# A change to a kernel

A Trainium2 kernel in raw Bass. Each change is traced through the code before it is run; then its result is given, and at the end why.

## The inputs

The reference program's inputs, by name, type and shape:

~~~text
x: float32 [3125, 256]
src: int32 [100000]
dst: int32 [100000]
edge_attr_3: float32 [100000, 3]
edge_attr_4: float32 [100000, 4]
edge_attr_8: float32 [100000, 8]
edge_weight: float32 [100000]
L0_gnn_W6: float32 [256, 256]
L0_gnn_b6: float32 [256]
L0_gnn_W7: float32 [256, 256]
L0_gnn_b7: float32 [256]
L0_gnn_Wp: float32 [256, 256]
L0_gnn_bp: float32 [256]
L1_gnn_w1_s: float32 [64, 64]
L1_gnn_w1_v: float32 [64, 64]
L1_gnn_wsc_s: float32 [64, 64]
L1_gnn_wsc_v: float32 [64, 64]
L1_gnn_w2_s: float32 [128, 64]
L1_gnn_w2_v: float32 [128, 64]
L1_gnn_fc_w1: float32 [8, 64]
L1_gnn_fc_w2: float32 [64, 64]
L1_gnn_fc_w3: float32 [64, 256]
L1_gnn_g_s: float32 [64]
L1_gnn_g_v: float32 [64]
L2_gnn_W: float32 [256, 256]
L2_gnn_a_src: float32 [8, 32]
L2_gnn_a_dst: float32 [8, 32]
L2_gnn_edge_W: float32 [256, 3]
L2_gnn_edge_b: float32 [256]
L2_gnn_bias: float32 [256]
L3_gnn_W: float32 [256, 256]
L3_gnn_b: float32 [256]
~~~

## The kernel

This version passes the check below. Parts that the changes do not touch are left out, as marked.

~~~python
from contextlib import ExitStack
import numpy as np
import concourse.bass as bass
from concourse import mybir
F32, I32, BF16 = mybir.dt.float32, mybir.dt.int32, mybir.dt.bfloat16
ALU, ACT, AX = mybir.AluOpType, mybir.ActivationFunctionType, mybir.AxisListType
def up(n, m):
    return -(-n // m) * m
P = 128
N, E, D = 3125, 100000, 256
NB = -(-N // P)
NPAD = NB * P
LAST = N - (NB - 1) * P
BJ = 16
EJ = up(-(-E // P), BJ)
EF = E - (P - 1) * EJ
PADS = EJ - EF
SUB = 32
NBD = NPAD // SUB
H, HD = 8, 32
MUL = 64
NCD = up((E + (P - 1) * -(-N // SUB)) // P, 16)
GS = 2
NUS = up((E + (GS * P - 1) * NB) // (GS * P), 16)
NCS = NUS * GS
RD, RS = 8, 16
D_IDX, D_DL, D_W, D_EA, D_ONE, D_DL32 = 0, 1, 2, 3, 6, 7
S_IDX, S_SL, S_SH, S_EA = 0, 1, 2, 6
TW = D + H
BIG = float(2.0 ** 100)
EPS0, EPS1 = 1e-12, 1e-5
class Signal:
    def __init__(self, sem):
        self.s, self.base = sem, 0
    def n(self, k):
        return self.base + k
    def over(self, k):
        self.base += k
class Slots:
    def __init__(self, sems):
        self.sems, self.base = sems, [0] * len(sems)
    def s(self, c, ring):
        return self.sems[c % ring]
    def n(self, c, ring):
        return self.base[c % ring] + 16 * (c // ring + 1)
    def over(self, items, ring):
        for c in range(items):
            self.base[c % ring] += 16
class Numbers:
    def __init__(self, eng, regs, row, top):
        self.eng, self.regs, self.row, self.top, self.first = eng, regs, row, top, None
    def at(self, i):
        if self.first != i // 16:
            self.first = i // 16
            self.eng.load(self.regs, self.row[0:1, self.first * 16:self.first * 16 + 16])
        return self.eng.snap(self.regs[i % 16], min_val=0, max_val=self.top)
def program(nc, t, out):
    with ExitStack() as ctx:
        v, a, pe, g, sp = nc.vector, nc.scalar, nc.tensor, nc.gpsimd, nc.sync
        known = {}
        def signal(name):
            if name not in known:
                known[name] = Signal(ctx.enter_context(nc.semaphore(name)))
            return known[name]
        def again(old, count):
            new = Signal(old.s)
            new.over(old.base + count)
            return new
        def slots(name, n):
            return Slots([ctx.enter_context(nc.semaphore(f"{name}{k}")) for k in range(n)])
        def dram(name, shape, dt=F32):
            return nc.dram_tensor(name, shape, dt, kind="Internal").ap()
        def sb(name, width, dt=F32, parts=P):
            return ctx.enter_context(nc.sbuf_tensor(name, [parts, width], dt))[:, :]
        ps = [ctx.enter_context(nc.psum_tensor(f"bank{i}", [P, 512], F32))[:, :] for i in range(8)]
# ... lines 76 to 84 left out
        JD, JS = up(NCD, P) // P, up(NUS, P) // P
        b32_dram, blk_d_dram = dram("b32_dram", (P, JD), I32), dram("blk_d_dram", (P, JD), I32)
        blk_s_dram = dram("blk_s_dram", (P, JS), I32)
        ident, iota = sb("ident", P), sb("iota", P)
        lane = sb("lane", 1)
        rec_d = sb("rec_d_sb", NCD * RD)
        big = sb("big", max(NCS * RS, NCD * H + NB * TW))
# ... lines 92 to 98 left out
        ring = sb("ring", 6100)
        wts = sb("wts", 2432)
        small = sb("small", 800)
        x3 = x.rearrange("p (b k) -> p b k", b=NB)
        recd3 = rec_d.rearrange("p (c r) -> p c r", r=RD)
        recd3i = rec_d.bitcast(I32).rearrange("p (c r) -> p c r", r=RD)
        def cut(buf, at, n, *dims):
            r = buf[:, at:at + n]
            if len(dims) == 2:
                r = r.rearrange("p (a b) -> p a b", a=dims[0])
            if len(dims) == 3:
                r = r.rearrange("p (a b c) -> p a b c", a=dims[0], b=dims[1])
            return r
        def lanes(col, n, k):
            return col.rearrange("p (n o) -> p n o", o=1).to_broadcast([col.shape[0], n, k])
        def rows(row, n, k):
            return row.rearrange("p (o k) -> p o k", o=1).to_broadcast([row.shape[0], n, k])
        def two(name):
            return t[name].rearrange("(k p) n -> p k n", p=P)
        def everywhere(name, n):
            return t[name].rearrange("(o n) -> o n", o=1).to_broadcast([P, n])
        def by_rank(table):
            rows_in = table.shape[0] - PADS
            return table[0:rows_in].rearrange("(p c) r -> p (c r)", p=P)
        v_step, a_step = signal("vector_step"), signal("scalar_step")
        def then_v(ins):
            ins.then_inc(v_step.s, 1)
            v_step.over(1)
            v.wait_ge(v_step.s, v_step.n(0))
        def then_a(ins):
            ins.then_inc(a_step.s, 1)
            a_step.over(1)
            a.wait_ge(a_step.s, a_step.n(0))
        met = signal("engines_met")
        def meet():
            for eng in (v, a, pe, g):
                eng.drain().then_inc(met.s, 1)
            for eng in (v, a, pe, g, sp):
                eng.wait_ge(met.s, met.n(4))
            met.over(4)
        def registers(eng, name):
            return [eng.alloc_register(f"{name}{i}") for i in range(16)]
# ... lines 141 to 150 left out
        picks_done, bcast_used = signal("picks_done"), signal("bcast_used")
        rows_ready, fields_staged = signal("rows_ready"), signal("fields_staged")
        bcast_in = slots("bcast_in", 2)
        numbers_ready, numbers_out, numbers_in = signal("numbers_ready"), signal("numbers_out"), signal("numbers_in")
        scattered_s, scattered_d, deg_kept = signal("scattered_s"), signal("scattered_d"), signal("degrees_kept")
        src_i = idx_s[:, 0:EJ]
        at = [0]
        def take(width, dt=F32):
            r = big[:, at[0]:at[0] + width]
            at[0] += width
            assert at[0] <= big.shape[1]
            return r.bitcast(dt) if dt != F32 else r
        dst_i, w_raw = take(EJ, I32), take(EJ)
        key_f = [take(EJ) for _ in range(2)]
        key_lo = [take(EJ // 2, BF16) for _ in range(2)]
        key_hi = [take(EJ // 2, BF16) for _ in range(2)]
        LW, HW = BJ * P // 2, (BJ * NB + 1) // 2
        WW = (BJ * 3 * NB + 1) // 2
        hot_lo = [take(LW, BF16).rearrange("p (j k) -> p j k", j=BJ) for _ in range(2)]
        hot_hi = [take(HW, BF16)[:, 0:BJ * NB].rearrange("p (j k) -> p j k", j=BJ) for _ in range(2)]
        hot_w = [take(WW, BF16)[:, 0:BJ * 3 * NB].rearrange("p (j s k) -> p j s k", j=BJ, s=3) for _ in range(2)]
        cnt_lo = [take(LW, BF16).rearrange("p (j k) -> p j k", j=BJ) for _ in range(2)]
        cnt_hi = [take(HW, BF16)[:, 0:BJ * NB].rearrange("p (j k) -> p j k", j=BJ) for _ in range(2)]
        snap = [take((BJ + 1) * NB).rearrange("p (j k) -> p j k", j=BJ + 1) for _ in range(2)]
        row_of = [take(EJ, I32) for _ in range(2)]
        QUARTERS = 4
        EH = EJ // QUARTERS
# ... lines 178 to 186 left out
        tmp_i = turned_key[0][:, 0:EJ].bitcast(I32)
        o += 7 * P
        picked_rows = ring[:, o:o + BJ * NB].rearrange("p (j k) -> p j k", j=BJ)
        o += BJ * NB
        earlier = ring[:, o:o + 2 * BJ]
        o += 2 * BJ
        place, place_lo, place_hi = (ring[:, o + k * BJ:o + (k + 1) * BJ] for k in range(3))
        place_i, place_j = (ring[:, o + (3 + k) * BJ:o + (4 + k) * BJ].bitcast(I32) for k in range(2))
        o += 5 * BJ
        ends_s, ends_d = ring[:, o:o + NB], ring[:, o + NB:o + NB + NBD]
        o += NB + NBD
        zeros, pad_lane = ring[:, o:o + 1], ring[:, o + 1:o + 2]
        assert o + 3 <= ring.shape[1]
        HT = BJ // 2
        lane_hot = [cut(wts, k * HT * P, HT * P, HT, P) for k in range(2)]
        lower, left = wts[:, 2 * HT * P:2 * HT * P + P], wts[:, 0:EJ]
        ident_b = wts[:, 2 * HT * P + P:2 * HT * P + P + P // 2].bitcast(BF16)
        hot_bank = [ps[bank].bitcast(BF16) for bank in (1, 7)]
        ones, before, before32 = small[:, 0:P], small[:, P:2 * P], small[:, 2 * P:3 * P]
        iota_b = small[:, 3 * P:3 * P + P // 2].bitcast(BF16)
        o = 3 * P + P // 2
        nodes, start = small[:, o:o + NB], small[:, o + NB:o + 2 * NB]
        o += 2 * NB
        units, firsts = small[:, o:o + NBD], small[:, o + NBD:o + 2 * NBD]
        units_i = small[:, o + 2 * NBD:o + 3 * NBD].bitcast(I32)
        assert o + 3 * NBD <= small.shape[1]
        pad_s, pad_d = sl_s[:, 0:NCS], norm[:, 0:NCD]
        counted = ring[:, 0:JD * NBD]
        number_s, number_d = deg_d[:, 0:JS], deg_d[:, JS:JS + JD]
        bucket_of, bucket_i = ring[:, 1000:1000 + JD], ring[:, 1100:1100 + JD].bitcast(I32)
        bucket_i32, block_i = ring[:, 1200:1200 + JD].bitcast(I32), ring[:, 1300:1300 + JD].bitcast(I32)
        DIN = 9600
        NBATCH = EJ // BJ
        def prepare_pool():
            g.iota(iota, [[1, P]], base=0, channel_multiplier=0,
                   allow_small_or_imprecise_dtypes=True).then_inc(made.s, 1)
            g.iota(lane, [[0, 1]], base=0, channel_multiplier=1,
                   allow_small_or_imprecise_dtypes=True).then_inc(made.s, 1)
            g.memset(pad_s, 0.0).then_inc(made.s, 1)
# ... lines 226 to 229 left out
            g.memset(pad_d.rearrange("p (c r) -> p c r", r=RD)[:, :, D_DL32], -1.0).then_inc(made.s, 1)
            g.iota(number_s, [[1, JS]], base=0, channel_multiplier=JS,
                   allow_small_or_imprecise_dtypes=True).then_inc(number_made.s, 1)
            g.iota(number_d, [[1, JD]], base=0, channel_multiplier=JD,
                   allow_small_or_imprecise_dtypes=True).then_inc(number_made.s, 1)
            g.wait_ge(prefilled.s, 32)
            g.wait_ge(attrs_staged.s, 4 * QUARTERS)
            g.wait_ge(fields_staged.s, 1)
            for k, (stage, table, landed) in enumerate(((stage_s, rec_s_dram, scattered_s),
                                                        (stage_d, rec_d_dram, scattered_d))):
                for j in range(EJ):
                    if j % BJ == 0:
                        g.wait_ge(rows_ready.s, k * NBATCH + j // BJ + 1)
                    g.indirect_dma_start(
                        out=table, out_offset=bass.IndirectOffsetOnAxis(ap=row_of[k][:, j:j + 1], axis=0),
                        in_=stage[:, j, :], in_offset=None).then_inc(landed.s, 16)
        def lane_rows(name, j0, nj):
            inner = 1 if len(t[name].shape) == 1 else t[name].shape[1]
            flat = t[name] if inner == 1 else t[name].rearrange("e k -> (e k)")
            whole = flat[0:127 * EJ * inner].rearrange("(p n) -> p n", p=127)[:, j0 * inner:(j0 + nj) * inner]
            last = flat[127 * EJ * inner:E * inner].rearrange("(p n) -> p n", p=1)
            parts = [(0, whole[0:112]), (112, whole[112:127])]
            if j0 < EF:
                parts.append((127, last[:, j0 * inner:min(j0 + nj, EF) * inner]))
            return parts
        def load_lanes(buf, name, j0, nj, landed):
            for p0, part in lane_rows(name, j0, nj):
                sp.dma_start(buf[p0:p0 + part.shape[0], 0:part.shape[1]], part).then_inc(landed.s, 16)
        def prepare_sync():
# ... lines 259 to 263 left out
            sp.dma_start(rec_d_dram[0:P * NCD].rearrange("(p n c) r -> p n (c r)", p=P, n=RD),
                         rows(pad_d, RD, NCD)).then_inc(prefilled.s, 16)
            sp.dma_start(rec_s_dram[0:P * NCS].rearrange("(p n c) r -> p n (c r)", p=P, n=RS),
                         rows(pad_s, RS, NCS)).then_inc(prefilled.s, 16)
            for part in range(QUARTERS):
                if part:
# ... lines 270 to 296 left out
        def prepare_scalar():
# ... lines 298 to 300 left out
            for part in range(QUARTERS):
                js = slice(part * EH, (part + 1) * EH)
                landed += 16 * 3 * (3 if part * EH < EF else 2)
                a.wait_ge(attrs_in.s, landed)
                a.copy(stage_s[:, js, S_SH:S_SH + 4], ea4_raw).then_inc(attrs_staged.s, 1)
                a.copy(stage_s[:, js, S_EA:S_EA + 8], ea8_raw).then_inc(attrs_staged.s, 1)
                a.copy(stage_d[:, js, D_EA:D_EA + 3], ea3_raw).then_inc(attrs_staged.s, 1)
                a.copy(stage_d[:, js, D_W], w_raw[:, js]).then_inc(attrs_staged.s, 1)
            for k in range(2):
                for b in range(NBATCH):
                    at_b = k * NBATCH + b
                    for half in range(2):
                        a.wait_ge(lanes_turned.s, 2 * at_b + half + 1)
                        if at_b >= 1:
                            a.wait_ge(picks_done.s, 2 * (at_b - 1) + half + 1)
                        a.copy(lane_hot[half].rearrange("p j e -> p (j e)"), hot_bank[half]).then_inc(lanes_hot.s, 1)
                    a.wait_ge(prefix_done.s, at_b + 1)
                    if at_b >= 2:
# ... lines 319 to 321 left out
        def count_tensor(k, b):
            at_b = k * NBATCH + b
            pe.wait_ge(counted_hot.s, at_b + 1)
            for q in range(BJ):
                ins = pe.matmul(ps[0][:, k * NB:(k + 1) * NB], cnt_lo[at_b % 2][:, q, :], cnt_hi[at_b % 2][:, q, :],
                                start=(b == 0 and q == 0), stop=(b == NBATCH - 1 and q == BJ - 1))
            ins.then_inc(counted_used.s, 1)
        def start_tensor(k):
            pe.wait_ge(totals.s, k + 1)
            pe.matmul(ps[0][:, 4 * NB:5 * NB], before32 if k else before, nodes, start=True, stop=True)
            if k == 0:
                pe.matmul(ps[0][:, 5 * NB:6 * NB], ones, nodes, start=True, stop=True).then_inc(offsets_in.s, 1)
            else:
                pe.matmul(ps[0][:, 5 * NB:9 * NB], ones, firsts[:, 0:4 * NB], start=True, stop=True
                          ).then_inc(offsets_in.s, 1)
            pe.wait_ge(start_ready.s, k + 1)
        def rank_tensor(k, b):
            at_b, nk = k * NBATCH + b, BJ + 1
            pe.wait_ge(ranked_hot.s, at_b + 1)
            for half in range(2):
                if at_b >= 1:
                    pe.wait_ge(lanes_hot.s, 2 * (at_b - 1) + half + 1)
                for q in range(HT):
                    ins = pe.transpose(hot_bank[half][:, q * P:(q + 1) * P], hot_lo[at_b % 2][:, half * HT + q, :],
                                       ident_b)
                ins.then_inc(lanes_turned.s, 1)
# ... lines 348 to 350 left out
            bank = ps[2 + at_b % 2]
            pe.matmul(bank[:, 0:nk * NB].rearrange("p (j k) -> p j k", j=nk), ident, rows(carry, nk, NB),
                      start=True, stop=False)
            for q in range(BJ):
                ins = pe.matmul(bank[:, (q + 1) * NB:nk * NB].rearrange("p (j k) -> p j k", j=BJ - q),
                                hot_lo[at_b % 2][:, q, :], rows(hot_hi[at_b % 2][:, q, :], BJ - q, NB),
                                start=False, stop=(q == BJ - 1))
            ins.then_inc(prefix_done.s, 1)
            for q in range(BJ):
                pe.matmul(ps[6][:, k * P:k * P + 3 * NB], hot_lo[at_b % 2][:, q, :],
                          hot_w[at_b % 2][:, q].rearrange("p s k -> p (s k)"),
                          start=(b == 0 and q == 0), stop=(b == NBATCH - 1 and q == BJ - 1))
        def pick_tensor(k, b):
            at_b = k * NBATCH + b
            pe.wait_ge(prefix_kept.s, at_b + 1)
            if at_b >= 2:
                pe.wait_ge(rows_ready.s, at_b - 1)
            for half in range(2):
                pe.wait_ge(lanes_hot.s, 2 * at_b + half + 1)
                for q in range(half * HT, (half + 1) * HT):
                    ins = pe.matmul(ps[4 + at_b % 2][:, q * NB:(q + 1) * NB], lane_hot[half][:, q - half * HT, :],
                                    snap[at_b % 2][:, q, :], start=True, stop=True)
                ins.then_inc(picks_done.s, 1)
        def prepare_tensor():
            for k in range(2):
                pe.wait_ge(keys_ready.s, k + 1)
                for q in range(7):
                    width = min(P, EJ - q * P)
                    ins = pe.transpose(ps[2 + 2 * k + q // 4][0:width, (q % 4) * P:(q % 4 + 1) * P],
                                       key_f[k][:, q * P:q * P + width], ident)
                ins.then_inc(key_turned.s, 1)
            for b in range(NBATCH):
                count_tensor(0, b)
            start_tensor(0)
            pe.wait_ge(key_kept.s, 2)
            for b in range(NBATCH):
                rank_tensor(0, b)
                count_tensor(1, b)
                pick_tensor(0, b)
            start_tensor(1)
            for b in range(NBATCH):
                rank_tensor(1, b)
                pick_tensor(1, b)
        def field(out_f, key, shift, mask):
            then_v(v.tensor_scalar(tmp_i, key, shift, mask, ALU.logical_shift_right, ALU.bitwise_and))
            then_v(v.tensor_copy(out_f, tmp_i))
        def count_vector(k, b):
            js, at_b = slice(b * BJ, (b + 1) * BJ), k * NBATCH + b
            if at_b >= 2:
                v.wait_ge(counted_used.s, at_b - 1)
            v.tensor_tensor(cnt_lo[at_b % 2], rows(iota_b, BJ, P), lanes(key_lo[k][:, js], BJ, P), ALU.is_equal)
            v.tensor_tensor(cnt_hi[at_b % 2], rows(iota_b[:, 0:NB], BJ, NB), lanes(key_hi[k][:, js], BJ, NB),
                            ALU.is_equal).then_inc(counted_hot.s, 1)
        def start_vector(k, unit, ends):
            parts = 4 if k else 1
            nb = NB * parts
            v.wait_ge(counted_used.s, (k + 1) * NBATCH)
            if k:
                v.wait_ge(prefix_done.s, NBATCH)
            then_v(v.tensor_copy(nodes, ps[0][:, k * NB:(k + 1) * NB]))
            if k:
                then_v(v.memset(firsts, 0.0))
                for q in range(4):
                    v.tensor_copy(firsts[q * SUB:(q + 1) * SUB, q * NB:(q + 1) * NB], nodes[q * SUB:(q + 1) * SUB, :])
            v.drain().then_inc(totals.s, 1)
            v.wait_ge(offsets_in.s, k + 1)
            held = ps[0][:, 5 * NB:(5 + parts) * NB].rearrange("p (q b) -> p b q", q=parts)
            u_i = units_i[:, 0:nb].rearrange("p (b q) -> p b q", q=parts)
            then_v(v.tensor_scalar(u_i, held, float(unit - 1), None, ALU.add))
            then_v(v.tensor_scalar(units_i[:, 0:nb], units_i[:, 0:nb], unit.bit_length() - 1, None,
                                   ALU.logical_shift_right))
            then_v(v.tensor_copy(units[:, 0:nb], units_i[:, 0:nb]))
            then_v(v.tensor_tensor_scan(ends, units[:, 0:nb], zeros.to_broadcast([P, nb]), 0.0, ALU.add, ALU.add))
            then_v(v.tensor_tensor(firsts[:, 0:nb], ends, units[:, 0:nb], ALU.subtract))
            first3 = firsts[:, 0:nb].rearrange("p (b q) -> p b q", q=parts)
            for q in range(parts):
                lo, hi = (q * SUB, (q + 1) * SUB) if k else (0, P)
                ins = v.tensor_scalar(start[lo:hi, :], first3[lo:hi, :, q], float(unit), None, ALU.mult)
            then_v(ins)
            v.tensor_tensor(start, start, ps[0][:, 4 * NB:5 * NB], ALU.add).then_inc(start_ready.s, 1)
        def rank_vector(k, b):
            js, at_b = slice(b * BJ, (b + 1) * BJ), k * NBATCH + b
            if at_b >= 2:
                v.wait_ge(picks_done.s, 2 * (at_b - 1))
            v.tensor_tensor(hot_lo[at_b % 2], rows(iota_b, BJ, P), lanes(key_lo[k][:, js], BJ, P), ALU.is_equal)
            then_v(v.tensor_tensor(hot_hi[at_b % 2], rows(iota_b[:, 0:NB], BJ, NB), lanes(key_hi[k][:, js], BJ, NB),
                                   ALU.is_equal))
            v.tensor_tensor(hot_w[at_b % 2], hot_hi[at_b % 2].rearrange("p j (o k) -> p j o k", o=1)
                            .to_broadcast([P, BJ, 3, NB]),
                            w_part[:, :, js].rearrange("p s (j o) -> p j s o", o=1).to_broadcast([P, BJ, 3, NB]),
                            ALU.mult).then_inc(ranked_hot.s, 1)
            v.wait_ge(bcast_in.s(at_b, 2), bcast_in.n(at_b, 2))
            for q in range(BJ):
                at_q = (at_b % 2) * BJ + q
                ins = v.scalar_tensor_tensor(out=bcast[at_b % 2][:, q, :], in0=bcast[at_b % 2][:, q, :],
                                             scalar=key_f[k][:, b * BJ + q:b * BJ + q + 1], in1=lower,
                                             op0=ALU.is_equal, op1=ALU.mult, accum_out=earlier[:, at_q:at_q + 1])
            ins.then_inc(bcast_used.s, 1)
        def rows_vector(k, b, chunks):
            js, at_b = slice(b * BJ, (b + 1) * BJ), k * NBATCH + b
            v.wait_ge(bcast_used.s, at_b + 1)
            v.wait_ge(picks_done.s, 2 * at_b + 2)
            then_v(v.tensor_tensor(picked_rows, hot_hi[at_b % 2],
                                   ps[4 + at_b % 2][:, 0:BJ * NB].rearrange("p (j k) -> p j k", j=BJ), ALU.mult))
            then_v(v.tensor_reduce(place, picked_rows, AX.X, ALU.add))
            then_v(v.tensor_tensor(place, place, earlier[:, (at_b % 2) * BJ:(at_b % 2 + 1) * BJ], ALU.add))
            then_v(v.tensor_copy(place_i, place))
            v.tensor_scalar(place_j, place_i, P - 1, None, ALU.bitwise_and)
            then_v(v.tensor_scalar(place_i, place_i, 7, None, ALU.logical_shift_right))
            v.tensor_copy(place_lo, place_j)
            then_v(v.tensor_copy(place_hi, place_i))
            padded = max(0, EF - b * BJ)
            if padded < BJ:
                n = BJ - padded
                then_v(v.tensor_scalar(place[:, 0:n], iota[:, 0:n], float(P * chunks + b * BJ + padded - EF), pad_lane,
                                       ALU.add, ALU.mult))
                then_v(v.tensor_tensor(place_hi[:, padded:BJ], place_hi[:, padded:BJ], place[:, 0:n], ALU.add))
            v.scalar_tensor_tensor(out=row_of[k][:, js], in0=place_lo, scalar=float(chunks), in1=place_hi,
                                   op0=ALU.mult, op1=ALU.add).then_inc(rows_ready.s, 1)
        def degrees_vector(k, deg):
            then_v(v.tensor_reduce(deg[:, 0:NB], ps[6][:, k * P:k * P + 3 * NB].rearrange("p (s b) -> p b s", s=3),
                                   AX.X, ALU.add))
        def bucket_numbers(nb, j, number, ends, out_i):
            c3 = counted[:, 0:j * nb].rearrange("p (j b) -> p j b", j=j)
            then_v(v.tensor_tensor(c3, rows(ends, j, nb), lanes(number, j, nb), ALU.is_le))
            then_v(v.tensor_reduce(bucket_of[:, 0:j], c3, AX.X, ALU.add))
            return v.tensor_scalar(out_i[:, 0:j], bucket_of[:, 0:j], float(nb - 1), None, ALU.min)
        def prepare_vector():
            for buf in (src_i, dst_i):
                v.memset(buf[:, EF:EJ], 4095)
            v.memset(w_raw[:, EF:EJ], 0.0)
            v.drain().then_inc(consts.s, 1)
            v.memset(stage_s[:, :, 14:16], 0.0)
            v.memset(stage_d[:, :, D_ONE], 1.0)
            v.memset(ones, 1.0)
            then_v(v.memset(zeros, 0.0))
            v.drain().then_inc(consts.s, 1)
            v.wait_ge(made.s, 2)
            v.tensor_scalar(ident, iota, lane[:, 0:1], None, ALU.is_equal)
            v.tensor_scalar(before, iota, lane[:, 0:1], None, ALU.is_gt)
            v.tensor_scalar(lower, iota, lane[:, 0:1], None, ALU.is_lt)
            v.tensor_scalar(pad_lane, lane, float(P - 1), None, ALU.is_equal)
            v.tensor_scalar(ident_b, iota, lane[:, 0:1], None, ALU.is_equal)
            then_v(v.tensor_copy(iota_b, iota))
            ins = v.tensor_copy(before32, before)
            then_v(ins)
            for q in range(3):
                ins = v.memset(before32[q * SUB:(q + 1) * SUB, (q + 1) * SUB:P], 0.0)
            then_v(ins)
            for k, (key, landed) in enumerate(((src_i, src_in), (dst_i, dst_in))):
                v.wait_ge(landed.s, 48)
                v.tensor_copy(key_f[k], key).then_inc(keys_ready.s, 1)
                field(key_lo[k], key, 0, P - 1)
                field(key_hi[k], key, 7, (1 << 20) - 1)
            field(stage_s[:, :, S_SL], src_i, 0, P - 1)
            field(stage_d[:, :, D_DL], dst_i, 0, P - 1)
            field(stage_d[:, :, D_DL32], dst_i, 0, SUB - 1)
            v.tensor_copy(stage_s.bitcast(I32)[:, :, S_IDX], dst_i)
            v.tensor_copy(stage_d.bitcast(I32)[:, :, D_IDX], src_i)
            v.drain().then_inc(fields_staged.s, 1)
            for k in range(2):
                v.wait_ge(key_turned.s, k + 1)
                for q in range(7):
                    width = min(P, EJ - q * P)
                    ins = v.tensor_copy(turned_key[k][0:width, q * P:(q + 1) * P],
                                        ps[2 + 2 * k + q // 4][0:width, (q % 4) * P:(q % 4 + 1) * P])
                ins.then_inc(key_kept.s, 1)
            for b in range(NBATCH):
                count_vector(0, b)
            v.wait_ge(w_in.s, 48)
            then_v(v.tensor_copy(w_part[:, 0, :], w_raw))
            then_v(v.tensor_tensor(left, w_raw, w_part[:, 0, :], ALU.subtract))
            then_v(v.tensor_copy(w_part[:, 1, :], left))
            then_v(v.tensor_tensor(left, left, w_part[:, 1, :], ALU.subtract))
            then_v(v.tensor_copy(w_part[:, 2, :], left))
            start_vector(0, GS * P, ends_s)
            for b in range(NBATCH + 1):
                if b < NBATCH:
                    rank_vector(0, b)
                    count_vector(1, b)
                if b >= 1:
# ... lines 532 to 559 left out
        RW = 16
# ... lines 561 to 577 left out
        NG = NCS // 8
        def mlp_vector():
            v.wait_ge(scattered_s.s, 16 * EJ)
            v.memset(fc_all, 0.0).then_inc(fc_zeroed.s, 1)
            v.wait_ge(fc_in.s, 16 * 18)
            then_v(v.tensor_scalar(fc3, fc3, 0.125, None, ALU.mult))
            v.tensor_scalar(fc3[:, 2 * MUL:3 * MUL], fc3[:, 2 * MUL:3 * MUL], 0.5773502691896258, None,
                            ALU.mult).then_inc(fc_scaled.s, 1)
            v.wait_ge(din_turned.s, 1)
            v.tensor_copy(din_t, ps[4][0:NB, 0:P]).then_inc(din_ready.s, 1)
# ... lines 588 to 616 left out
        def mlp_tensor():
            pe.wait_ge(deg_kept.s, 1)
            pe.wait_ge(fc_scaled.s, 1)
            for n in range(8 * NG + 14):
# ... lines 621 to 646 left out
                if 0 <= c < NCS:
                    i, k = c // 8, c % 8
                    half = slice((k % 2) * MUL, (k % 2) * MUL + MUL)
                    if k == 0:
                        pe.wait_ge(second_act.s, i + 1)
                    if c >= 3:
                        pe.wait_ge(w_kept.s, c - 2)
                    pe.matmul(ps[5 + c % 3][:, 0:D], h2[half, i % 2, (k // 2) * P:(k // 2) * P + P],
                              fc3[half, :], start=True, stop=True).then_inc(third_done.s, 1)
            pe.wait_ge(deg_kept.s, 1)
            pe.wait_ge(second_act.s, NG)
# ... lines 658 to 714 left out
        def root_scalar(buf):
            a.wait_ge(var_ready.s, var_ready.n(1))
            a.activation(buf, buf, ACT.Sqrt).then_inc(root_ready.s, 1)
            var_ready.over(1)
        def reciprocal_of_root(buf):
            v.wait_ge(root_ready.s, root_ready.n(1))
            root_ready.over(1)
            then_v(v.reciprocal(buf, buf))
# ... lines 723 to 735 left out
        def write_table(table, view):
            sp.wait_ge(table_ready.s, table_ready.n(1))
            sp.dma_start(table.rearrange("(b p) k -> p b k", p=P), view).then_inc(table_out.s, 16)
            table_ready.over(1)
            table_out.over(16)
        def load(buf, src):
            sp.dma_start(buf, src).then_inc(weights_in.s, 16)
            weights_in.over(16)
# ... lines 744 to 761 left out
        def linear_keep(b):
            a.wait_ge(col_turned.s, col_turned.n(b + 1))
            if b >= 4:
                a.wait_ge(col_product.s, col_product.n(b - 3))
            a.copy(turned[:, b % 4, :], ps[b % 4][:, 0:D]).then_inc(col_kept.s, 1)
        def linear_scalar():
            for b in range(NB):
                linear_keep(b)
        def linear_over():
            for s in (col_turned, col_kept, col_product, col_ended):
                s.over(NB)
        def relu_bias_vector(view, bias):
            for b in range(NB):
                v.wait_ge(col_product.s, col_product.n(b + 1))
                v.tensor_tensor(view[:, b, :], ps[4 + b % 4][:, 0:D], bias, ALU.add).then_inc(col_ended.s, 1)
                v.wait_ge(col_ended.s, col_ended.n(b + 1))
                ins = v.tensor_scalar(view[:, b, :], view[:, b, :], 0.0, None, ALU.max)
            return ins
# ... lines 780 to 783 left out
        RG = 24
        gathered = slots("gathered", RG)
        w6, w7, wp = (cut(wts, k * 512, 512, 2, D) for k in range(3))
        b6, b7, bp = (wts[:, 1536 + k * D:1536 + (k + 1) * D] for k in range(3))
        staged = cut(big, 0, NB * TW, NB, TW)
        acc0 = cut(acc, 0, NB * D, NB, D)
# ... lines 790 to 792 left out
        picked = cut(ring, 4096, 8 * P, 8, P)
        din_e, root = small[:, 0:8], small[:, 16:32]
        def first_sync():
            load(w6, two("L0_gnn_W6"))
# ... lines 797 to 807 left out
        def first_pool():
            g.wait_ge(table_out.s, table_out.n(0))
            g.wait_ge(rec_in.s, 16)
            for c in range(NCD):
                if c >= RG:
                    g.wait_ge(summed.s, summed.n(c - RG + 1))
                g.indirect_dma_start(
                    out=xg[:, c % RG, :], out_offset=None, in_=x_table,
                    in_offset=bass.IndirectOffsetOnAxis(ap=recd3i[:, c, D_IDX:D_IDX + 1], axis=0)
                ).then_inc(gathered.s(c, RG), 16)
        def first_vector():
# ... lines 819 to 827 left out
            for n in range(NCD + 16):
                c = n - 2
                if 0 <= c < NCD and c % 8 == 0:
                    i = c // 8
                    if i >= 3:
                        v.wait_ge(weighed.s, weighed.n(8 * i - 16))
                    v.tensor_tensor(dst_hot[i % 3], rows(iota, 8, P), lanes(recd3[:, 8 * i:8 * i + 8, D_DL], 8, P),
                                    ALU.is_equal).then_inc(hot_made.s, 1)
                c = n - 3
                if 0 <= c < NCD:
# ... lines 838 to 883 left out
        def first_tensor():
            for c in range(NCD):
                pe.wait_ge(gathered.s(c, RG), gathered.n(c, RG))
                pe.wait_ge(weighed.s, weighed.n(c + 1))
                if c >= 8:
                    pe.wait_ge(added.s, added.n(c - 7))
                pe.matmul(ps[c % 8][:, 0:D], onehot[:, c % 8, :], xg[:, c % RG, 0:D],
                          start=True, stop=True).then_inc(summed.s, 1)
# ... lines 892 to 902 left out
        def h6_vector():
            v.wait_ge(weights_in.s, weights_in.n(0))
            relu_bias_vector(h6, b6).then_inc(table_ready.s, 1)
# ... lines 906 to 915 left out
        def gather_pool(slot, table, index, count, ring_len):
            g.wait_ge(table_out.s, table_out.n(0))
            for c in range(count):
                if c >= ring_len:
                    g.wait_ge(summed.s, summed.n(c - ring_len + 1))
                g.indirect_dma_start(
                    out=slot[:, c % ring_len, :], out_offset=None, in_=table,
                    in_offset=bass.IndirectOffsetOnAxis(ap=index(c), axis=0)).then_inc(gathered.s(c, ring_len), 16)
        def second_vector():
            then_v(v.memset(acc0, 0.0))
            blk = Numbers(v, regs_v, blk_d_row, NB - 1)
            for n in range(NCD + 2):
                if n < NCD:
                    if n >= 4:
                        v.wait_ge(summed.s, summed.n(n - 3))
                    v.tensor_scalar(hot4[:, n % 4, :], iota, recd3[:, n, D_DL:D_DL + 1], norm[:, n:n + 1],
                                    ALU.is_equal, ALU.mult).then_inc(weighed.s, 1)
                c = n - 2
                if c >= 0:
# ... lines 935 to 939 left out
        def second_tensor():
            for c in range(NCD):
                pe.wait_ge(gathered.s(c, R2), gathered.n(c, R2))
                pe.wait_ge(weighed.s, weighed.n(c + 1))
                if c >= 8:
                    pe.wait_ge(added.s, added.n(c - 7))
                pe.matmul(ps[c % 8][:, 0:D], hot4[:, c % 4, :], hg[:, c % R2, :],
                          start=True, stop=True).then_inc(summed.s, 1)
# ... lines 948 to 961 left out
        def residual_vector():
            for b in range(NB):
                v.wait_ge(col_product.s, col_product.n(b + 1))
                v.tensor_tensor(x3[:, b, :], x3[:, b, :], ps[4 + b % 4][:, 0:D], ALU.add).then_inc(col_ended.s, 1)
                v.wait_ge(col_ended.s, col_ended.n(b + 1))
                ins = v.tensor_tensor(x3[:, b, :], x3[:, b, :], bp, ALU.add)
            then_v(ins)
# ... lines 969 to 975 left out
        recs3 = cut(big, 0, NCS * RS, NCS, RS)
        w1 = wts[0:MUL, 0:2 * MUL]
        wsc = wts[0:MUL, 128:128 + 2 * MUL]
        w2 = wts[:, 256:256 + 2 * MUL]
        gain_s, gain_v = wts[:, 1280:1280 + MUL], wts[:, 1344:1344 + MUL]
        acc1 = cut(acc, 0, NB * 512, NB, 512)
        turned1 = cut(ring, 0, 1024, 2, 512)
        neg_sl = norm[:, 0:NCS]
        keys_kept = signal("keys_kept")
        def vector_parts(bank, b):
            for q in range(4):
                part = x3[:, b, 0:MUL] if q == 0 else x3[:, b, MUL + q - 1:4 * MUL:3]
                ins = pe.transpose(bank[0:MUL, q * P:(q + 1) * P], part, ident)
            return ins
        def parts_product(bank, at0, cols, weights):
            for q in range(4):
                w = weights[:, 0:MUL] if q == 0 else weights[:, MUL:2 * MUL]
                ins = pe.matmul(bank[:, at0 + q * MUL:at0 + (q + 1) * MUL], cols[0:MUL, q * P:(q + 1) * P], w,
                                start=True, stop=True)
            return ins
        def y_sync():
            sp.dma_start(big[:, 0:NCS * RS], by_rank(rec_s_dram)).then_inc(rec_in.s, 16)
            load(w1[:, 0:MUL], t["L1_gnn_w1_s"])
            load(w1[:, MUL:2 * MUL], t["L1_gnn_w1_v"])
            load(wsc[:, 0:MUL], t["L1_gnn_wsc_s"])
            load(wsc[:, MUL:2 * MUL], t["L1_gnn_wsc_v"])
            load(w2[:, 0:MUL], t["L1_gnn_w2_s"])
            load(w2[:, MUL:2 * MUL], t["L1_gnn_w2_v"])
            load(gain_s, everywhere("L1_gnn_g_s", MUL))
            load(gain_v, everywhere("L1_gnn_g_v", MUL))
            write_table(y_table, acc1[:, :, 0:D])
# ... lines 1007 to 1019 left out
        def y_scalar():
            for b in range(NB):
                a.wait_ge(col_turned.s, col_turned.n(b + 1))
                if b >= 2:
                    a.wait_ge(col_product.s, col_product.n(b - 1))
                a.copy(turned1[0:MUL, b % 2, :], ps[b % 2][0:MUL, :]).then_inc(col_kept.s, 1)
        def y_vector():
            v.wait_ge(rec_in.s, 32)
            v.tensor_copy(idx_s, recs3.bitcast(I32)[:, :, S_IDX])
            then_v(v.tensor_copy(sl_s, recs3[:, :, S_SL]))
            v.tensor_scalar(neg_sl, sl_s, -1.0, None, ALU.mult).then_inc(keys_kept.s, 1)
            for b in range(NB):
                v.wait_ge(col_product.s, col_product.n(b + 1))
                ins = v.tensor_scalar(acc1[:, b, 0:D], ps[2 + b % 2][:, 0:D], 0.125, None, ALU.mult)
                ins.then_inc(col_ended.s, 1)
            v.wait_ge(col_ended.s, col_ended.n(NB))
            v.drain().then_inc(table_ready.s, 1)
            v.wait_ge(weights_in.s, weights_in.n(0))
# ... lines 1038 to 1044 left out
        RY = 7
# ... lines 1046 to 1055 left out
        w_rows_in = slots("w_rows_in", W1)
        oh1 = [cut(wts, 1408 + 512 * k, 512, 4, P) for k in range(2)]
        scaled_y, reduced, dotted = signal("scaled_y"), signal("reduced"), signal("dotted")
        mixed, mids_v, mids_g = signal("mixed"), signal("mids_v"), signal("mids_g")
        def third_sync():
            for c in range(NCS):
                if c >= W1:
                    sp.wait_ge(mixed.s, c - W1 + 1)
                sp.dma_start(w_rows[:, c % W1, :], weights_dram[c]).then_inc(w_rows_in.s(c, W1), 16)
        def vector_part(eng, c):
            m = mid[:, c % 2, :]
            vec = m[:, 0:3 * P].rearrange("p (d s u) -> p d s u", d=3, s=2)
            return eng.tensor_tensor(vec[:, :, 0, :], rows(m[:, 512:576], 3, MUL),
                                     lanes(recs3[:, c, S_SH + 1:S_SH + 4], 3, MUL), ALU.mult)
        def third_pool():
            for n in range(NCS + 6):
# ... lines 1072 to 1084 left out
        def third_scalar():
            a.wait_ge(keys_kept.s, 1)
            for n in range(NCS + 7):
# ... lines 1088 to 1098 left out
                if 0 <= c < NCS:
                    i, hot = c // 4, oh1[c // 4 % 2]
                    if c % 4 == 0 and i >= 2:
                        a.wait_ge(summed.s, summed.n(4 * i - 4))
                    ins = a.activation(hot[:, c % 4, :], iota, ACT.Abs, bias=neg_sl[:, c:c + 1])
                    if c % 4 == 3:
                        then_a(ins)
                        a.activation(hot, hot, ACT.Relu, bias=1.0, scale=-1.0).then_inc(hot_made.s, 1)
        def third_vector():
            then_v(v.memset(acc, 0.0))
            blk = Numbers(v, regs_v, blk_s_row, NB - 1)
            for n in range(NCS + 3):
                c = n
                if c < NCS:
# ... lines 1113 to 1118 left out
                    if c >= 2:
                        v.wait_ge(summed.s, summed.n(c - 1))
                    v.tensor_tensor(vec[:, :, 1, :], rows(w[:, MUL:2 * MUL], 3, MUL),
                                    slot[:, 2 * MUL:].rearrange("p (d u) -> p d u", d=3), ALU.mult)
                    v.wait_ge(reduced.s, c + 1)
# ... lines 1124 to 1163 left out
        o1 = cut(big, 0, NB * D, NB, D)
        dn = small[:, 0:NB]
        sq, ss = cut(ring, 2100, D, D), cut(small, 50, 2 * NB, 2, NB)
        turned_a, turned_x = cut(ring, 0, 1024, 2, 512), cut(ring, 1024, 1024, 2, 512)
        squared = signal("squared")
# ... lines 1169 to 1186 left out
        def output_scalar():
            root_scalar(dn)
            for n in range(NB + 2):
# ... lines 1190 to 1196 left out
                if b >= 0:
# ... lines 1198 to 1203 left out
                    a.activation(sq[:, MUL:D], o1[:, b, MUL:D], ACT.Square,
                                 accum_out=ss[:, 1, b:b + 1]).then_inc(squared.s, 1)
            root_scalar(small[:, 50:50 + 2 * NB])
        def output_vector():
            v.tensor_scalar(dn, deg_s[:, NB:2 * NB], 1.0, None, ALU.max).then_inc(var_ready.s, 1)
# ... lines 1209 to 1217 left out
            v.tensor_scalar(ss[:, 1, :], ss[:, 1, :], 1.0 / (3 * MUL), EPS1, ALU.mult,
                            ALU.add).then_inc(var_ready.s, 1)
            reciprocal_of_root(small[:, 50:50 + 2 * NB])
            for b in range(NB):
                ov = o1[:, b, MUL:D].rearrange("p (d u) -> p d u", d=3)
                xv = x3[:, b, MUL:D].rearrange("p (u d) -> p d u", d=3)
                v.scalar_tensor_tensor(out=o1[:, b, 0:MUL], in0=o1[:, b, 0:MUL], scalar=ss[:, 0, b:b + 1],
                                       in1=gain_s, op0=ALU.mult, op1=ALU.mult)
                then_v(v.scalar_tensor_tensor(out=ov, in0=ov, scalar=ss[:, 1, b:b + 1], in1=rows(gain_v, 3, MUL),
                                              op0=ALU.mult, op1=ALU.mult))
                v.tensor_tensor(x3[:, b, 0:MUL], x3[:, b, 0:MUL], o1[:, b, 0:MUL], ALU.add)
# ... lines 1229 to 1261 left out
        def attention_tensor():
            pe.wait_ge(weights_in.s, weights_in.n(0))
            for ki in range(2):
                for ko in range(2):
                    ins = pe.transpose(ps[4 + ki][:, ko * P:(ko + 1) * P], w_att[:, ko, ki * P:(ki + 1) * P], ident)
            ins.then_inc(att_turned.s, 1)
            pe.wait_ge(att_kept.s, 1)
            linear_tensor(x3, w_att_t)
        def attention_scalar():
            for n in range(NB + 3):
                if n < NB:
                    linear_keep(n)
                b = n - 3
                if b >= 0:
                    a.wait_ge(col_product.s, col_product.n(b + 1))
                    if b >= 1:
                        a.wait_ge(col_ended.s, col_ended.n(b))
                    a.copy(hsrc[:, b, 0:D], ps[4 + b % 4][:, 0:D])
                    a.copy(hdst[:, b, 0:D], ps[4 + b % 4][:, 0:D]).then_inc(heads_kept.s, 1)
# ... lines 1281 to 1325 left out
        RB = 16
# ... lines 1327 to 1334 left out
        def logits_sync():
            for c in range(NCD):
                sp.wait_ge(gathered.s(c, R3), gathered.n(c, R3))
                sp.dma_start(rows_spill[c], ag[:, c % R3, 0:D]).then_inc(spill.s(c, R3), 16)
        def masked_part(eng, c):
            k = c % 4
            return eng.tensor_tensor(spread[:, k, :].rearrange("p (h n) -> p h n", h=H), rows(miss[:, k, :], H, SUB),
                                     lanes(alpha[:, c, :], H, SUB), ALU.add)
# ... lines 1343 to 1360 left out
        def one_hots_scalar(i, hot):
            for k in range(4):
                ins = a.activation(hot[:, k, :], iota, ACT.Abs, bias=neg_dl[:, 4 * i + k:4 * i + k + 1])
            then_a(ins)
            a.activation(hot, hot, ACT.Relu, bias=1.0, scale=-1.0).then_inc(hot_made.s, 1)
        def keep_turned_hots(i):
            a.copy(oh2_t[:, 4 * (i % 2):4 * (i % 2) + 4, :].rearrange("p k e -> p (k e)"),
                   ps[0]).then_inc(turned_kept.s, 1)
# ... lines 1369 to 1395 left out
        def turn_hots(i, hot):
            for k in range(4):
                ins = pe.transpose(ps[0][:, k * P:(k + 1) * P], hot[:, k, :], ident)
            ins.then_inc(hot_turned.s, 1)
# ... lines 1400 to 1528 left out
        def sums_sync():
            for c in range(NCD):
                if c >= RB:
                    sent = msgs_g if c % 2 else msgs_v
                    sp.wait_ge(sent.s, sent.n((c - RB) // 2 + 1))
                sp.dma_start(hs[:, c % RB, :], rows_spill[c]).then_inc(spill.s(c, RB), 16)
        def weighted_rows(eng, c):
            eng.wait_ge(exps.s, exps.n(c // 4 + 1))
            eng.wait_ge(spill.s(c, RB), spill.n(c, RB))
            if c >= 8:
                eng.wait_ge(summed.s, summed.n(c - 7))
            return eng.tensor_tensor(msg[:, c % 8, 0:D].rearrange("p (h d) -> p h d", h=H),
                                     hs[:, c % RB, :].rearrange("p (h d) -> p h d", h=H),
                                     lanes(msg[:, c % 8, D:TW], H, HD), ALU.mult)
        def sums_pool():
            for c in range(1, NCD, 2):
                weighted_rows(g, c).then_inc(msgs_g.s, 1)
# ... lines 1546 to 1635 left out
        def attention_end_vector():
            then_v(v.tensor_scalar(den, hsrc[:, :, D:TW], 1e-10, None, ALU.max))
            then_v(v.reciprocal(den, den))
            for b in range(NB):
                o2 = hsrc[:, b, 0:D]
                v.tensor_tensor(o2.rearrange("p (h d) -> p h d", h=H), o2.rearrange("p (h d) -> p h d", h=H),
                                lanes(den[:, b, :], H, HD), ALU.mult)
                then_v(v.tensor_tensor(x3[:, b, :], x3[:, b, :], bias, ALU.add))
                ins = v.tensor_tensor(x3[:, b, :], x3[:, b, :], o2, ALU.add)
            then_v(ins)
            layernorm_vector()
# ... lines 1647 to 1656 left out
        def scaled_vector():
            v.tensor_scalar(dinv, deg_d[:, NB:2 * NB], 1.0, None, ALU.add).then_inc(var_ready.s, 1)
            reciprocal_of_root(dinv)
            v.wait_ge(weights_in.s, weights_in.n(0))
            for b in range(NB):
                v.wait_ge(col_product.s, col_product.n(b + 1))
                v.tensor_tensor(scaled[:, b, :], ps[4 + b % 4][:, 0:D], b3, ALU.add).then_inc(col_ended.s, 1)
                v.wait_ge(col_ended.s, col_ended.n(b + 1))
                ins = v.tensor_scalar(scaled[:, b, :], scaled[:, b, :], dinv[:, b:b + 1], None, ALU.mult)
            ins.then_inc(table_ready.s, 1)
            then_v(v.memset(acc0, 0.0))
# ... lines 1668 to 1683 left out
        def fourth_tensor():
            for c in range(NCS):
                u = c // GS
                pe.wait_ge(hot_made.s, hot_made.n(c + 1))
                pe.wait_ge(gathered.s(c, R4), gathered.n(c, R4))
                if c % GS == 0 and u >= 4:
                    pe.wait_ge(added.s, added.n(u - 3))
                pe.matmul(ps[4 + u % 4][:, 0:D], oh4[:, c % 4, :], sg[:, c % R4, :],
                          start=(c % GS == 0), stop=(c % GS == GS - 1)).then_inc(summed.s, 1)
        def end_vector():
            v.wait_ge(added.s, added.n(NUS))
            for b in range(NB):
                then_v(v.tensor_tensor(acc0[:, b, :], acc0[:, b, :], scaled[:, b, :], ALU.add))
                ins = v.scalar_tensor_tensor(out=x3[:, b, :], in0=acc0[:, b, :], scalar=dinv[:, b:b + 1],
                                             in1=x3[:, b, :], op0=ALU.mult, op1=ALU.add)
            then_v(ins)
            layernorm_vector()
            v.drain().then_inc(table_ready.s, 1)
        def end_sync():
            sp.wait_ge(table_ready.s, table_ready.n(1))
            sp.dma_start(out[0:(NB - 1) * P, :].rearrange("(b p) k -> p b k", p=P),
                         x3[:, 0:NB - 1, :]).then_inc(stored.s, 16)
            sp.dma_start(out[(NB - 1) * P:N, :], x3[0:LAST, NB - 1, :]).then_inc(stored.s, 16)
            sp.wait_ge(stored.s, 32)
# ... lines 1708 to 1729 left out
_INS = ['x', 'src', 'dst', 'edge_attr_3', 'edge_attr_4', 'edge_attr_8', 'edge_weight', 'L0_gnn_W6', 'L0_gnn_b6',
# ... lines 1731 to 1734 left out
def kernel(**inputs):
# ... lines 1736 to 1739 left out
    for name in _INS:
        arr = np.ascontiguousarray(inputs[name])
        arrays[f"in_{name}"] = arr
        tensors[name] = nc.dram_tensor(f"in_{name}", arr.shape, mybir.dt.from_np(arr.dtype), kind="ExternalInput").ap()
    result = nc.dram_tensor("result", (N, D), F32, kind="ExternalOutput").ap()
# ... lines 1745 to 1748 left out
~~~

## The check

Each version is built for the chip and then run in the instruction-level simulator with its race detector on. The run must end, and the outputs must be finite and agree with the reference within bounds. A version can fail by a data race, a semaphore race, a deadlock, NaN or inf, wrong values, a read of memory that it has not written, or a refusal by the build. The simulator fills memory that was never written with NaN and refuses most reads of bytes that still belong to an earlier tile.

## Change 1, to the kernel above

~~~diff
--- before.py
+++ after.py
@@ -199,11 +199,11 @@
         assert o + 3 <= ring.shape[1]
         HT = BJ // 2
         lane_hot = [cut(wts, k * HT * P, HT * P, HT, P) for k in range(2)]
-        lower, left = wts[:, 2 * HT * P:2 * HT * P + P], wts[:, 0:EJ]
+        left = wts[:, 0:EJ]
         ident_b = wts[:, 2 * HT * P + P:2 * HT * P + P + P // 2].bitcast(BF16)
         hot_bank = [ps[bank].bitcast(BF16) for bank in (1, 7)]
+        iota_p, lower_p = ps[6][:, 2 * P:3 * P], ps[6][:, 3 * P:4 * P]
         ones, before, before32 = small[:, 0:P], small[:, P:2 * P], small[:, 2 * P:3 * P]
-        iota_b = small[:, 3 * P:3 * P + P // 2].bitcast(BF16)
         o = 3 * P + P // 2
         nodes, start = small[:, o:o + NB], small[:, o + NB:o + 2 * NB]
         o += 2 * NB
@@ -398,8 +398,8 @@
             js, at_b = slice(b * BJ, (b + 1) * BJ), k * NBATCH + b
             if at_b >= 2:
                 v.wait_ge(counted_used.s, at_b - 1)
-            v.tensor_tensor(cnt_lo[at_b % 2], rows(iota_b, BJ, P), lanes(key_lo[k][:, js], BJ, P), ALU.is_equal)
-            v.tensor_tensor(cnt_hi[at_b % 2], rows(iota_b[:, 0:NB], BJ, NB), lanes(key_hi[k][:, js], BJ, NB),
+            v.tensor_tensor(cnt_lo[at_b % 2], rows(iota_p, BJ, P), lanes(key_lo[k][:, js], BJ, P), ALU.is_equal)
+            v.tensor_tensor(cnt_hi[at_b % 2], rows(iota_p[:, 0:NB], BJ, NB), lanes(key_hi[k][:, js], BJ, NB),
                             ALU.is_equal).then_inc(counted_hot.s, 1)
         def start_vector(k, unit, ends):
             parts = 4 if k else 1
@@ -432,8 +432,8 @@
             js, at_b = slice(b * BJ, (b + 1) * BJ), k * NBATCH + b
             if at_b >= 2:
                 v.wait_ge(picks_done.s, 2 * (at_b - 1))
-            v.tensor_tensor(hot_lo[at_b % 2], rows(iota_b, BJ, P), lanes(key_lo[k][:, js], BJ, P), ALU.is_equal)
-            then_v(v.tensor_tensor(hot_hi[at_b % 2], rows(iota_b[:, 0:NB], BJ, NB), lanes(key_hi[k][:, js], BJ, NB),
+            v.tensor_tensor(hot_lo[at_b % 2], rows(iota_p, BJ, P), lanes(key_lo[k][:, js], BJ, P), ALU.is_equal)
+            then_v(v.tensor_tensor(hot_hi[at_b % 2], rows(iota_p[:, 0:NB], BJ, NB), lanes(key_hi[k][:, js], BJ, NB),
                                    ALU.is_equal))
             v.tensor_tensor(hot_w[at_b % 2], hot_hi[at_b % 2].rearrange("p j (o k) -> p j o k", o=1)
                             .to_broadcast([P, BJ, 3, NB]),
@@ -443,7 +443,7 @@
             for q in range(BJ):
                 at_q = (at_b % 2) * BJ + q
                 ins = v.scalar_tensor_tensor(out=bcast[at_b % 2][:, q, :], in0=bcast[at_b % 2][:, q, :],
-                                             scalar=key_f[k][:, b * BJ + q:b * BJ + q + 1], in1=lower,
+                                             scalar=key_f[k][:, b * BJ + q:b * BJ + q + 1], in1=lower_p,
                                              op0=ALU.is_equal, op1=ALU.mult, accum_out=earlier[:, at_q:at_q + 1])
             ins.then_inc(bcast_used.s, 1)
         def rows_vector(k, b, chunks):
@@ -488,10 +488,10 @@
             v.wait_ge(made.s, 2)
             v.tensor_scalar(ident, iota, lane[:, 0:1], None, ALU.is_equal)
             v.tensor_scalar(before, iota, lane[:, 0:1], None, ALU.is_gt)
-            v.tensor_scalar(lower, iota, lane[:, 0:1], None, ALU.is_lt)
             v.tensor_scalar(pad_lane, lane, float(P - 1), None, ALU.is_equal)
             v.tensor_scalar(ident_b, iota, lane[:, 0:1], None, ALU.is_equal)
-            then_v(v.tensor_copy(iota_b, iota))
+            v.tensor_copy(iota_p, iota)
+            then_v(v.tensor_scalar(lower_p, iota, lane[:, 0:1], None, ALU.is_lt))
             ins = v.tensor_copy(before32, before)
             then_v(ins)
             for q in range(3):
~~~

### Trace

1. The diff, hunk by hunk.
 - Hunk 1: `lower` (SBUF, `wts` columns 2048:2176) and `iota_b` (SBUF bf16, in `small`) are dropped. `iota_p = ps[6][:, 256:384]` and `lower_p = ps[6][:, 384:512]` are new, fp32, in PSUM bank 6. `left` and the later offset `o` are unchanged.
 - Hunk 2: `count_vector` reads `iota_p` in both comparisons.
 - Hunk 3: `rank_vector` reads `iota_p` for `hot_lo` and `hot_hi`.
 - Hunk 4: the 16 `scalar_tensor_tensor` per batch in `rank_vector` take `in1=lower_p`.
 - Hunk 5: `prepare_vector` writes `iota_p` and `lower_p` instead of `iota_b` and `lower`.
 No semaphore is added or removed.

2. Constants. N=3125 gives NB=25. ceil(100000/128)=782, raised to a multiple of 16, gives EJ=784. NBATCH=49, BJ=16, HT=8, and EF=100000-127*784=432.

3. Is the column range free within bank 6? The printed writer there in the ranking phase is `pe.matmul(ps[6][:, k * P:k * P + 3 * NB], ...)`: columns 0:75 for k=0 and 128:203 for k=1. The new ranges begin at 256 and end at 512, exactly the 2 KiB bank. The bytes are disjoint, and the indices are in range.

4. Does `start=(b == 0 and q == 0)` destroy the constants? At k=0 and again at k=1 the first matmul clears written-bits of the bank. The Trainium skill's PSUM page says that such a matmul clears bits, not data, and that unwritten bytes keep their old values. No later matmul writes columns 256:512 in the printed code, so the values survive. Closed for values.

5. Are the operands legal? `iota_p` and `lower_p` are written as fp32 by VectorE, a 4-byte dtype, at aligned starts. Each `tensor_tensor` has one PSUM input, `rows(iota_p, ...)`, and one SBUF input, `key_lo` or `key_hi`. Each `scalar_tensor_tensor` has `bcast` in SBUF, `lower_p` in PSUM and a pointer scalar in SBUF. One PSUM tensor input per VectorE instruction keeps the limit. Comparing fp32 0..127 with bf16 keys is exact, since those integers fit bf16. The loss of bf16 costs speed at most.

6. Are the constants written before their first read? `v.tensor_copy(iota_p, iota)` comes after `v.wait_ge(made.s, 2)`, and the next instruction, on `lower_p`, is inside `then_v`, so the vector queue waits on its completion. VectorE is a strict FIFO, and two further `then_v` calls follow before any key is read. The first reader, `count_vector(0, 0)`, comes much later. Nothing unwritten is read. Whether a left-out line still names `iota_b` or `lower` cannot be told; the printed uses are all altered.

7. Does bank 6 collide during the first phase? The transposes of the keys go to `ps[2 + 2 * k + q // 4]` with q up to 6: banks 2, 3, 4, 5. `count_tensor(0, b)` writes `ps[0]`. While `count_vector(0, 0..48)` reads bank 6, TensorE is in banks 0 and 2 to 5. `start_tensor(0)` also stays in bank 0. This stretch closes by bank number.

8. The ranking phase, first trip, k=0, b=0, at_b=0. VectorE makes `hot_lo[0]`, `hot_hi[0]`, then `hot_w[0]` with `.then_inc(ranked_hot.s, 1)`, value 1. It next waits for `bcast_in`, a DMA slot, and issues 16 `scalar_tensor_tensor` reading `lower_p` in bank 6; only the last increments `bcast_used`. After that, `count_vector(1, 0)` with at_b=49 waits `counted_used >= 48`; `start_vector(0)` has already waited for 49, so it passes at once. It reads `iota_p`, bank 6 again, over 16x128 and 16x25 elements per partition.

9. TensorE on the same trip. `pe.wait_ge(ranked_hot.s, 1)` passes. Two groups of 8 transposes go to banks 1 and 7; with at_b=0 there is no `lanes_hot` wait. Three lines are left out there (348 to 350). Then the prefix matmuls go to `ps[2]`, and the last increments `prefix_done`. Immediately afterwards, 16 matmuls write `ps[6][:, 0:75]`, all 128 partitions.

10. Does any printed line order step 9's writes against step 8's reads? From VectorE to TensorE, the increments after `ranked_hot`=1 are `counted_hot`=50 and `ranked_hot`=2. TensorE waits for `counted_hot` only in `count_tensor(1, 0)`, after the bank 6 matmuls in program order. From TensorE to VectorE, nothing is attached to the bank 6 matmuls themselves; the `prefix_done` increment is on an earlier instruction. So neither side holds the other on the printed lines.

11. Could the left-out lines 348 to 350 close it? They sit ahead of the prefix matmul and their content is not shown. Even a wait there on earlier vector work of batch 0 would leave the next trip, so a later batch is tested.

12. Middle trip, b=10. VectorE enters `rank_vector(0, 10)`: it waits `picks_done >= 2*9 = 18`, the picks of batch 8. It then reads `iota_p`. Meanwhile TensorE, having finished `pick_tensor(0, 8)`, may run `rank_tensor(0, 9)`, whose `ranked_hot >= 10` was met by batch 9's `hot_w`. Its bank 6 matmuls can run beside VectorE's `hot_lo` read for batch 10. To exclude this, VectorE would need a signal issued after batch 9's bank 6 matmuls before starting batch 10. `picks_done` 18 comes before them, and before `rank_vector(0, 10)` the loop's intervening `count_vector(1, 9)` asks only for `counted_used >= 49+9-1 = 57`, which `count_tensor(1, 7)` supplies. Part of the loop body, lines 532 on, is left out. If `rows_vector(0, 8)` stands there, it waits `picks_done >= 18`, again batch 8. A wait at the head of TensorE's prefix could not hold VectorE either. The overlap stands for almost every batch.

13. Does disjointness of columns save it? The PSUM page says a bank in one 32-partition quadrant must not be touched by two engines at once, different addresses included, and that the hardware does not stall but raises `PSUM_COLLISION`. The matmuls and reads both cover all four quadrants. The check counts a PSUM bank conflict among data races. So the separation of step 3 is no defence.

14. Last trip and k=1. With b=48, `rank_vector(0, 48)` has the same shape: 16 reads of `lower_p` follow the `ranked_hot` increment that releases TensorE. For k=1, `rank_tensor(1, b)` writes columns 128:203 of the same bank beside `rank_vector(1, b)`, without the count work. Same exposure.

15. Other suspicions. `wts` columns 2048:2176 and the old `iota_b` space simply fall idle during preparation. No wait or increment was added or went away, so no new cycle or semaphore race arises. No SBUF grows.

16. Weighing. The constants keep their values, and the operands obey the VectorE rules. The fault is that read-only tables now share bank 6 with TensorE's accumulation of weighted degrees, whose 16 matmuls per batch have no completion signal that the table reads of the same and the next batch wait on, while `ranked_hot` releases TensorE before the `lower_p` reads run. The forecast is a PSUM bank conflict between TensorE writes and VectorE reads in the ranking loop, met in its early batches, ahead of any output comparison.

Verdict before the run: it fails with a data race (chance of passing: 4 in 100).

### Result

The version failed with a data race.

~~~text
PsumBankConflict: PSUM bank conflict (core 0): PE WRITE(bank6) and the earlier DVE READ(bank6) both use PSUM bank 6, partitions 0-31, and nothing orders them: the earlier instruction is DVE instruction #183 and engine PE is only synchronized with DVE instructions through #163.
Prior Instruction I-15140 : DVE TensorTensor out=[dt.bfloat16@big_set+13904:[[27280, 128], [1, 400]]] in=[dt.float32@bank6_set+256:[[512, 128], [0, 16], [1, 25]], dt.bfloat16@big_set+7856:[[27280, 128], [1, 16], [0, 25]]] op=AluOpType.is_equal  update:S[vector_step]++1
Current Instruction I-6914 :  PE Matmult out=[dt.float32@bank6_set:[[512, 128], [1, 75]]] in=[dt.bfloat16@big_set+14304:[[27280, 128], [1, 75]], dt.bfloat16@big_set+9408:[[27280, 128], [1, 128]]] start_tensor_calc=True stop_tensor_calc=False tile_size=(128, 128) tile_position=(0, 0) 
~~~

## Trying a fix

Step 12 found it, here one batch earlier: `big_set+7856` is `key_hi[0]` column 16, so DVE #183 makes `hot_hi[1]` for batch 1, beside batch 0's first bank 6 matmul (`14304`, `hot_w[0]`). #163 is batch 0's `hot_w`. Both directions need a wait.

~~~diff
--- before.py
+++ after.py
@@ -357,4 +357,7 @@
                                 start=False, stop=(q == BJ - 1))
             ins.then_inc(prefix_done.s, 1)
+            pe.wait_ge(bcast_used.s, at_b + 1)
+            if k == 0:
+                pe.wait_ge(counted_hot.s, NBATCH + b + 1)
             for q in range(BJ):
                 pe.matmul(ps[6][:, k * P:k * P + 3 * NB], hot_lo[at_b % 2][:, q, :],
@@ -431,6 +434,6 @@
         def rank_vector(k, b):
             js, at_b = slice(b * BJ, (b + 1) * BJ), k * NBATCH + b
-            if at_b >= 2:
-                v.wait_ge(picks_done.s, 2 * (at_b - 1))
+            if at_b >= 1:
+                v.wait_ge(picks_done.s, 2 * at_b)
             v.tensor_tensor(hot_lo[at_b % 2], rows(iota_p, BJ, P), lanes(key_lo[k][:, js], BJ, P), ALU.is_equal)
             then_v(v.tensor_tensor(hot_hi[at_b % 2], rows(iota_p[:, 0:NB], BJ, NB), lanes(key_hi[k][:, js], BJ, NB),
~~~

TensorE's bank 6 writes now follow VectorE's table reads of that batch, `count_vector(1, b)` included, and the next batch's reads follow `pick_tensor`, queued behind those writes. No semaphore is added. The new risk is a cycle: picks of batch b-1 need only `rows_vector` of b-3, already issued, and `count_vector(1, b)` needs only `count_tensor(1, b-2)`, so none appears. Left-out lines, such as the k=1 vector loop, are the remaining doubt. Chance of passing: 86 in 100.

The patched version passed the check.

The run confirms that the waits order the pair in the simulator and that the tables keep their values; the patched version was not run on a chip. No run tested either hunk alone. Both tables stay in bank 6.

The patch cures the fault with more order than needed: `2 * at_b` awaits the previous picks, giving up VectorE's overlap with them. A signal on the last bank 6 matmul would be tighter.

"One batch earlier" is false: step 12 has batches 10 and 9. "Need only `rows_vector`" omits `prefix_kept` and `lanes_hot`; "already issued" rests on a guess at left-out lines.

## Why change 1 failed

The PSUM page of the Trainium skill decides it: two engines must not use one bank and quadrant together, even at disjoint columns. In the passing kernel `lower` and `iota_b` stood in SBUF, so the reads of them shared no bank with TensorE's writes.

A chip is exposed as well: by that page overlap raises `PSUM_COLLISION` and mostly gives wrong reads. Actual overlap was not run.

The trace in hindsight. The forecast was right. Step 12 decided it, with `hot_lo` where the message has the `hot_hi` after it. Step 13 supplied the rule.

Step 10 is false as worded. It says "TensorE waits for `counted_hot` only in `count_tensor(1, 0)`"; `count_tensor(0, b)` waits for 1 to 49 earlier, and the later `count_tensor(1, b)` for 51 to 98. The value 50 is indeed awaited there, so the finding stands. Step 12 goes too far with "VectorE would need a signal": a TensorE wait for batch 10's table reads, ahead of batch 9's bank 6 matmuls, would also exclude that overlap. The message shows that TensorE had no such wait in batch 0.

The first result settles the doubt of steps 9 to 11 over the left-out lines ahead of the prefix matmul: they did not order this pair. Step 12 was open on the loop body left out. The pass of the patched version bears out step 4: the tables survive the matmuls that start in their bank.

To carry over. When a table moves from SBUF into spare columns of a PSUM bank, list every access by another engine, reads included, to that bank in the table's quadrants, and check that each is ordered with every access to the table; disjoint columns are no protection within a bank and quadrant.
